# A change to a kernel

A Trainium2 kernel in raw Bass. Each change is traced through the code before it is run; then its result is given, and at the end why.

## The inputs

The reference program's inputs, by name, type and shape:

~~~text
L0_attn_x: float32 [2, 2048, 128]
L0_attn_W_in: float32 [642, 128]
L0_attn_conv_w: float32 [384, 1, 4]
L0_attn_conv_b: float32 [384]
L0_attn_A_log: float32 [2]
L0_attn_dt_bias: float32 [2]
L0_attn_D_skip: float32 [2]
L0_attn_W_out: float32 [128, 256]
L0_ffn_w_gate: float32 [128, 8]
L0_ffn_w_noise: float32 [128, 8]
L0_ffn_Wd: float32 [8, 128, 64]
L0_ffn_bd: float32 [8, 64]
L0_ffn_Wu: float32 [8, 64, 128]
L0_ffn_bu: float32 [8, 128]
L1_attn_W_q: float32 [128, 128]
L1_ffn_router_w: float32 [8, 128]
L1_ffn_w1: float32 [8, 512, 128]
L1_ffn_b1: float32 [8, 512]
L1_ffn_w2: float32 [8, 128, 512]
L1_ffn_b2: float32 [8, 128]
~~~

## The kernel

This version passes the check below. Parts that the changes do not touch are left out, as marked.

~~~python
from contextlib import ExitStack
import concourse.bass as bass
from concourse import mybir
F32 = mybir.dt.float32
F32R = mybir.dt.float32r
I32 = mybir.dt.int32
U32 = mybir.dt.uint32
ALU = mybir.AluOpType
ACT = mybir.ActivationFunctionType
AX = mybir.AxisListType
P = 128
TILE = 512
CH = TILE // P
NT = 8
NB = 2
NCHUNK = NT * CH
H = 2
N = 64
TAPS = 4
HIST = TAPS - 1
NE = 8
M0 = 4
FT = 4
EPS = 1e-5
SERIES = 9
T = NT // NB * TILE
TC = T // P
BLK = 512
NCAP = T // BLK
NBK = 2 * T // BLK + NE - 1
BIAS = FT + 1
ROW = P + 2
NROW = NE * NCAP + NBK - NE
C_ID, C_TRI, C_ONE, C_REV = 0, P, 2 * P, 3 * P
# ... lines 35 to 40 left out
class Steps:
    def __init__(self, sem, per):
        self.sem, self.per = sem, per
# ... lines 44 to 48 left out
    def wait(self, eng, back=0):
        eng.wait_ge(self.sem, self.base + self.k - back)
# ... lines 51 to 54 left out
    def end(self):
        assert self.k == self.per, (self.sem, self.k, self.per)
def weave(*parts):
    parts = list(parts)
    while parts:
        for p in list(parts):
            if next(p, parts) is parts:
                parts.remove(p)
def advance(part, n):
    for _ in range(n):
        next(part, None)
# ... lines 66 to 96 left out
POOL_ROUND = (
# ... lines 98 to 101 left out
    (),
    ((MOE, 11, 3), (SSD, 5, 1), (FRONT, 4, 0)),
    ((SSD, 6, 1), (FRONT, 5, 0)),
# ... lines 105 to 113 stand in the diff
        if i == 0:
            after_first()
def in_round(table, i, b, stages):
# ... lines 117 to 125 left out
def build_kernel(nc, x, xT, W_inT, conv_w, conv_b, A_log, dt_bias, D_skip, W_outT, w_gate, WdT, bd,
                 Wu, bu, Wq, router_wT, w1T, w2T, bias, const, sel, pad, out, wd, xs_d, ys_d):
    ctx = ExitStack()
    with ctx:
        def sb(name, shape, dt=F32):
            return ctx.enter_context(nc.sbuf_tensor(name, shape, dt))
        def bank(name):
            return ctx.enter_context(nc.psum_tensor(name, [P, 512], F32))
        def sem(name):
            return ctx.enter_context(nc.semaphore(name))
# ... lines 136 to 140 left out
        small_sb = sb("small_sb", [P, 3, H])
        Wout_sb = sb("Wout_sb", [P, H, P])
# ... lines 143 to 150 left out
        ident = const_sb[:, C_ID:C_ID + P]
# ... lines 152 to 176 left out
        BC = [sb(f"BC{b}", [P, TILE]) for b in range(NB)]
        xs = [sb(f"xs{b}", [P, H, TILE]) for b in range(NB)]
        z2 = [sb(f"z2{b}", [P, H, TILE]) for b in range(NB)]
# ... lines 180 to 182 left out
        E = sb("E", [P, H, CH, P])
        Cs = sb("Cs", [N, H, TILE])
        xdt = sb("xdt", [P, H, CH, P])
# ... lines 186 to 191 left out
        x1 = [sb(f"x1{b}", [P, CH, P]) for b in range(NB)]
        x1T = sb("x1T", [P, TILE])
        x1T_hi, x1T_lo = sb("x1T_hi", [P, TILE], F32R), sb("x1T_lo", [P, TILE], F32R)
        h0 = sb("h0", [P, M0, TILE])
# ... lines 196 to 201 left out
        stats = {k: (sb(f"bn{k}", [P, CH, 6]), sb(f"mv{k}", [P, CH, 2]), sb(f"rstd{k}", [P, CH]))
                 for k in ("ln1", "ln2", "ln4")}
        shift = {k: sb(f"shift{k}", [P, CH]) for k in ("ln1", "ln2", "ln4")}
# ... lines 205 to 223 left out
        pos = [sb(f"pos{b}", [P, 2, TC], U32) for b in range(NB)]
# ... lines 225 to 230 left out
        kb = [sb(f"kb{b}", [P, NBK]) for b in range(NB)]
        bmul = sb("bmul", [P, NBK, BIAS, NE])
        bsel = [sb(f"bsel{b}", [P, NBK, BIAS]) for b in range(NB)]
# ... lines 234 to 249 stand in the diff
        LATE = NT - 2
        s_first = sem("s_first")
        s_in0 = sem("s_in0")
# ... lines 253 to 276 left out
        s_state = Steps(sem("s_state"), 1 + CH * H)
        s_yd, s_yg = sem("s_yd"), sem("s_yg")
        s_ln = {k: (Steps(sem(f"s_{k}"), (2 * CH if k == "ln4" else 1) + CH + (CH - 1)),
                    sem(f"s_{k}v"), sem(f"s_{k}r")) for k in ("ln1", "ln2", "ln4")}
        s_norm = {k: sem(f"s_{k}n") for k in ("ln1", "ln2", "ln4")}
# ... lines 282 to 289 left out
        s_x2T, s_G = sem("s_x2T"), sem("s_G")
# ... lines 291 to 303 left out
        s_did0, s_did = sem("s_did0"), sem("s_did")
        s_xt, s_xehi, s_xelo = sem("s_xt"), sem("s_xehi"), sem("s_xelo")
        s_up, s_relu, s_hhi, s_hlo, s_down = (sem(n) for n in
# ... lines 307 to 314 stand in the diff
            pe.matmul(dst, a_hi, b_hi, start=start, stop=False)
            pe.matmul(dst, a_hi, b_lo, start=False, stop=False)
            return pe.matmul(dst, a_lo, b_hi, start=False, stop=stop)
        @block.sync
        def _(sp_):
# ... lines 320 to 337 left out
            def tile(t, b):
# ... lines 339 to 347 left out
                if t >= 1:
                    sp_.wait_ge(s_ln["ln1"][0].sem, s_ln["ln1"][0].per * (t - 1) + 1)
                sp_.dma_start(x_sb[:], x[:, CH * t:CH * (t + 1), :]).then_inc(s_x, 16)
            for t in range(NT):
                tile(t, t % NB)
                lo, hi = t % 4 * NROW // 4 * BLK, (t % 4 + 1) * NROW // 4 * BLK
# ... lines 354 to 371 stand in the diff
                              wd[bass.ds(e, 1), :, :].rearrange("o p q -> (o p) q")).then_inc(s_stage[n % 2], 16)
            def back(u):
                b, i = divmod(u, NT // NB)
# ... lines 375 to 401 stand in the diff
            bn, mv, _ = stats[k]
            if t >= 1:
                dve.wait_ge(s_ln[k][2], 4 * t)
# ... lines 405 to 409 left out
            for c in range(CH):
                st.wait(dve, back=CH - 1)
                ins = nc.vector.bn_aggr(mv[:, c, :], bn[:, c, :])
                if c == CH - 1:
                    ins.then_inc(s_ln[k][1], 1)
# ... lines 415 to 418 left out
        def ln_pool(pool, k, t):
            bn, mv, rstd = stats[k]
            L, r, per = nc.gpsimd, s_ln[k][2], 4
            pool.wait_ge(s_ln[k][1], t + 1)
            if t >= 1:
                pool.wait_ge(s_norm[k], t)
            L.tensor_scalar(rstd[:], mv[:, :, 1], EPS, None, ALU.add).then_inc(r, 1)
            L.tensor_scalar(shift[k][:], mv[:, :, 0], -1.0, None, ALU.mult).then_inc(r, 1)
            pool.wait_ge(r, per * t + 1)
            L.tensor_tensor(rstd[:], rstd[:], half[:], ALU.pow).then_inc(r, 1)
            pool.wait_ge(r, per * t + 3)
            L.tensor_tensor(shift[k][:], shift[k][:], rstd[:], ALU.mult).then_inc(r, 1)
        def ln_act(act, k, t, x):
            act.wait_ge(s_ln[k][2], 4 * (t + 1))
            for c in range(CH):
                ins = nc.scalar.activation(x[:, c, :], x[:, c, :], ACT.Identity,
                                           scale=stats[k][2][:, c:c + 1], bias=shift[k][:, c:c + 1])
            ins.then_inc(s_norm[k], 1)
# ... lines 437 to 484 left out
        def router_act(act, t):
            act.wait_ge(s_ra.sem, s_ra.per * t + 12)
# ... lines 487 to 587 left out
        def sorter_act(act, b):
            act.wait_ge(s_rb.sem, s_rb.per * b + R_EXP2)
            nc.scalar.activation(e2[:], dd[:], ACT.Exp).then_inc(s_rbexp, 1)
            act.wait_ge(s_rb.sem, s_rb.per * b + R_GZ)
            nc.scalar.activation(gz[:], gz[:], ACT.Exp).then_inc(s_rbexp, 1)
        @block.tensor
        def _(pe):
# ... lines 595 to 608 left out
            def ssd(t, b, k):
                if k < H:
# ... lines 611 to 616 left out
                    for c in range(CH):
                        mm = pe.transpose(ps4[3][:, c, :], xs[b][:, h, c * P:(c + 1) * P], ident)
                    mm.then_inc(s_ssd, 1)
# ... lines 620 to 623 left out
                    else:
                        if t >= 3:
                            pe.wait_ge(s_G, t - 2)
                        if t >= 1:
                            pe.wait_ge(s_state.sem, s_state.per * t)
                    pe.matmul(ps[(2, 5)[h]][:, :], ones, dAU[:, h, :, :], start=True, stop=True
                              ).then_inc(s_ssd, 1)
                elif k == 2:
                    pe.wait_ge(s_xdt, 2 * t + 2)
                    for c in range(CH):
                        mm = pe.transpose(ps4[3][:, c, 0:N], BC[b][0:N, c * P:(c + 1) * P],
                                          ident[0:N, 0:N])
                    mm.then_inc(s_ssd, 1)
                    pe.wait_ge(s_C0, 16 * (t + 1))
                    if t >= 1:
                        pe.wait_ge(s_ln["ln1"][0].sem, s_ln["ln1"][0].per * (t - 1) + LN_RES)
                    for c in range(CH):
                        q = slice(c * P, (c + 1) * P)
                        mm = pe.matmul(ps4[4][:, c, :], BC[b][0:N, q], C0[b][:, q], start=True, stop=True)
                    mm.then_inc(s_ssd, 1)
                elif k < 5:
# ... lines 645 to 648 left out
                    else:
                        pe.wait_ge(s_state.sem, s_state.per * t + 1 + CH)
                    for c in range(CH):
                        mm = pe.matmul(ps4[2][0:N, c, :], Bw[:, h, c, :], xdt[:, h, c, :],
                                       start=True, stop=True)
                    mm.then_inc(s_ssd, 1)
                elif k < 7:
# ... lines 656 to 658 left out
                    pe.wait_ge(s_state.sem, s_state.per * t + 1 + CH * (h + 1))
                    if h == 1:
                        pe.wait_ge(s_yd, 2 * t + 1)
                    else:
                        if t >= 1:
                            pe.wait_ge(s_yd, 2 * t)
                        if t >= 2:
                            pe.wait_ge(s_ln["ln2"][0].sem, s_ln["ln2"][0].per * (t - 2) + LN_RES)
# ... lines 667 to 669 left out
                    for c in range(CH):
                        mm = pe.matmul(ps4[5][:, c, :], state[:, h, c, :], Cs[:, h, c * P:(c + 1) * P],
                                       start=False, stop=c == CH - 1, skip_group_check=True)
                    mm.then_inc(s_ssd, 1)
                elif k == 7:
                    pe.wait_ge(s_yg, 2 * t + 2)
                    pe.wait_ge(s_M, 2 * t + 2)
                    if t >= 2:
                        pe.wait_ge(s_x2T, t - 1)
                    for c in range(CH):
                        for h in range(H):
                            mm = pe.matmul(ps4[4][:, c, :], yg[b][:, h, c * P:(c + 1) * P],
                                           Wout_sb[:, h, :], start=h == 0, stop=h == 1)
                    mm.then_inc(s_scan, 1)
            A, B, A4, B4 = ps[6], ps[7], ps4[6], ps4[7]
            def moe(t, b, k):
                if k == 1:
# ... lines 687 to 689 left out
                    for c in range(CH):
                        mm = pe.transpose(A4[:, c, :], x1[b][:, c, :], ident)
                    mm.then_inc(s_moe, 1)
                elif k == 2:
# ... lines 694 to 696 left out
                    for c in range(CH):
                        mm = pe.matmul(B[:, c * NE:(c + 1) * NE], x1T[:, c * P:(c + 1) * P], wgate_sb[:],
                                       start=True, stop=True)
                    mm.then_inc(s_moe, 1)
# ... lines 701 to 712 left out
                elif k == 6:
                    pe.wait_ge(s_ra.sem, s_ra.per * (t + 1))
                    pe.wait_ge(s_moeA, 6 * t + A_H2)
                    for c in range(CH):
                        mm = pe.transpose(A4[0:2 * NE, c, :], g16[:, c, :].bitcast(F32), ident)
                    mm.then_inc(s_moe, 1)
# ... lines 719 to 726 left out
                elif k in (9, 10):
# ... lines 728 to 730 left out
                    if t > LATE:
                        pe.wait_ge(s_x2T, t)
                    for c in (0, 1) if k == 9 else (2, 3):
# ... lines 734 to 737 left out
                        mm = pe.matmul(ps4[5][:, c, :], gT[:, q], bu_r[:, 1, :], start=False, stop=True)
                    if k == 10:
                        mm.then_inc(s_moeO, 1)
            def tail(t, b, k):
                if k == 1:
                    pe.wait_ge(s_norm["ln2"], t + 1)
                    pe.wait_ge(s_ln["ln1"][0].sem, s_ln["ln1"][0].per * min(t + 2, NT))
                    pe.wait_ge(s_M, 2 * min(t + 3, NT))
                    pe.wait_ge(s_state.sem, s_state.per * min(t + 3, NT))
                    if t < LATE:
                        for c in range(CH):
                            mm = pe.transpose(ps4[4][:, c, :], x2[:, c, :], ident)
                        mm.then_inc(s_tail, 1)
                    for c in range(CH):
                        mm = pe.matmul(ps[2 if t < LATE else 5][:, 0:P], x2[:, c, :], x2[:, c, :], start=c == 0,
                                       stop=c == CH - 1)
                    mm.then_inc(s_tail, 1)
                    if t >= LATE:
                        pe.wait_ge(s_G, t + 1)
                        for c in range(CH):
                            mm = pe.transpose(ps4[5][:, c, :], x2[:, c, :], ident)
                        mm.then_inc(s_tail, 1)
            def attention(b, bank, part):
                if part == 0:
                    pe.wait_ge(s_G, NT // NB * (b + 1))
                    pe.wait_ge(s_x2T, NT // NB * (b + 1))
# ... lines 764 to 774 left out
            def half(g, bank, lag):
                b, i = divmod(g, TC // 2)
# ... lines 777 to 780 left out
                for k in range(2):
                    c = 2 * i + k
                    u = NT // NB * b + c // CH
                    mm = pe.matmul(bank[:, k * (P + NE):(k + 1) * (P + NE)],
                                   x2T[:, u, (c % CH) * P:(c % CH + 1) * P], KR[b][:], start=True, stop=True)
                mm.then_inc(s_pre, 1)
            def ranks(b, bank):
                pe.wait_ge(s_rb.sem, s_rb.per * b + R_SUM)
# ... lines 789 to 795 left out
            def turn_x(n):
                pe.wait_ge(s_xg[n % 2], 16 * (n // 2 + 1))
                if n == 0:
                    pe.wait_ge(s_x2T, LATE)
                    pe.wait_ge(s_ln["ln1"][0].sem, s_ln["ln1"][0].per * NT)
# ... lines 801 to 821 stand in the diff
                if f == 0:
                    pe.wait_ge(s_xehi, n + 1)
                    pe.wait_ge(s_xelo, n + 1)
                    pe.wait_ge(s_stage[n % 2], 16 * (n // 2 + 1))
                if q == 0:
                    pe.wait_ge(s_rb.sem, s_rb.per)
                    pe.wait_ge(s_Bw, 2 * NT)
                if q >= RU:
                    pe.wait_ge(s_hhi, q + 1 - RU)
                r, st = slice(f * P, (f + 1) * P), stage[n % 2]
                mm3(pe, ps[up_bank[q % RU]][:, :], st[:, 0, r], st[:, 1, r], xe_hi[n % 2], xe_lo[n % 2]
                    ).then_inc(s_up, 1)
            def down(q):
                n, f = divmod(q, FT)
                pe.wait_ge(s_hhi, q + 1)
                if f == 0:
                    if n == 0:
                        pe.wait_ge(s_G, LATE)
                        pe.wait_ge(s_state.sem, s_state.per * NT)
# ... lines 841 to 844 left out
                r, st, i, dst = slice(f * P, (f + 1) * P), stage[n % 2], q % RH, ps[down_bank[n % 2]][:, :]
                pe.matmul(dst, st[:, 2, r], h1_hi[i], start=f == 0, stop=False)
# ... lines 847 to 864 stand in the diff
                    if q == QA + 1:
                        attention(1, ps[7], 1)
# ... lines 867 to 879 stand in the diff
                if i == NT and g < 4:
                    for k in (0, 1):
# ... lines 882 to 889 stand in the diff
                        f(*a)
                    ahead(i, g)
            def time_steps():
                pe.wait_ge(s_in0, 16 * 6)
                for n in range(NCHUNK):
                    mm = pe.matmul(ps[7][:, n * H:(n + 1) * H], xT_sb[:, n // CH, (n % CH) * P:(n % CH + 1) * P],
                                   Win_sb[:, 640:642], start=True, stop=True)
                mm.then_inc(s_p0["pe"], 1)
# ... lines 898 to 901 left out
                pe.matmul(ps[6][:, 0:H * NCHUNK], tri, flat, start=True, stop=True)
                pe.matmul(ps[5][:, 0:H * NCHUNK], ones, flat, start=True, stop=True).then_inc(s_p0["pe"], 1)
                pe.wait_ge(s_p0["act"], 4)
# ... lines 905 to 911 stand in the diff
            def split(t, b, k):
                if t == 1 and k == 0:
# ... lines 914 to 918 left out
                if t >= 1:
                    act.wait_ge(s_tap.sem, s_tap.per * t)
# ... lines 921 to 923 left out
            def front(t, b, k):
# ... lines 925 to 931 left out
                elif k < 5:
# ... lines 933 to 935 left out
                    S.activation(z2[b][:, k - 3, :], ps[(b + k) % 2][:, :], ACT.Tanh, scale=0.5
# ... lines 937 to 942 left out
                if 2 <= k < 5:
                    i = k - 2
                    act.wait_ge(s_tap.sem, s_tap.per * t + (TAPS - 1) * (i + 1))
# ... lines 946 to 957 left out
            def ssd(t, b, k):
                if k < H:
# ... lines 960 to 970 left out
                    S.activation(E[:, k, :, :], E[:, k, :, :], ACT.Exp, scale=-1.0).then_inc(s_exp, 1)
            A, B = ps[6], ps[7]
# ... lines 973 to 994 left out
            def tail(t, b, k):
                if k == 0:
                    ln_act(act, "ln2", t, x2)
                else:
                    act.wait_ge(s_tail, 2 * t + (1 if t < LATE else 2))
                    S.activation(x2T[:, t, :], ps[4 if t < LATE else 5][:, :], ACT.Copy).then_inc(s_x2T, 1)
# ... lines 1001 to 1007 left out
            def norm(g):
                b, i = divmod(g, TC // 2)
                act.wait_ge(s_ln3r, 4 * (g + 1))
                act.wait_ge(s_pev, g + 1)
                for k in range(2):
                    at = slice(2 * g + k, 2 * g + k + 1)
                    ins = S.activation(x3[b][:, 2 * i + k, 0:P], xp[:, g % 4, k, 0:P], ACT.Identity,
                                       scale=rstd3[:, at], bias=shift3[:, at])
                ins.then_inc(s_ln3n, 1)
            def split_x(n):
                act.wait_ge(s_xt, n + 1)
                if n == 0:
                    act.wait_ge(s_wst, 16 * NT)
                if n >= 2:
                    act.wait_ge(s_up, FT * (n - 1))
                S.activation(xe_hi[n % 2], ps[4][:, :], ACT.Copy).then_inc(s_xehi, 1)
            def out_y(n):
                b, j = divmod(n, NBK)
                act.wait_ge(s_down, FT * (n + 1))
                if n >= 2:
# ... lines 1028 to 1042 stand in the diff
                    if q >= RH:
                        act.wait_ge(s_hlo, q + 1 - RH)
                    S.activation(h1[q % RH], bank[:, :], ACT.Relu, bias=bsel[b][:, j, f:f + 1]
                                 ).then_inc(s_relu, 1)
                    if q >= RH:
# ... lines 1048 to 1069 stand in the diff
                        keep(2 * g + k, ps[k])
                if i == NT and 1 <= g < 5:
                    for k in (0, 1):
# ... lines 1073 to 1080 stand in the diff
                        f(*a)
                    ahead(i, g)
            def time_steps():
# ... lines 1084 to 1089 left out
                ps6v = ps[6][:, 0:H * NCHUNK].rearrange("p (n h) -> p n h", h=H)
                ps5v = ps[5][:, 0:H * NCHUNK].rearrange("p (n h) -> p n h", h=H)
# ... lines 1092 to 1094 left out
                S.activation(cols[:, :, :, K_REST], cols[:, :, :, K_REST], ACT.Exp).then_inc(s_p0["act"], 1)
                S.activation(cols[:, :, :, K_TOT], cols[:, :, :, K_TOT], ACT.Exp).then_inc(s_p0["act"], 1)
                act.wait_ge(s_in, 16 * 10)
# ... lines 1098 to 1104 stand in the diff
            p0 = Steps(s_p0chain, 0)
            p0.begin(0)
            def do(ins):
# ... lines 1108 to 1123 left out
            def taps(t, b, i):
# ... lines 1125 to 1129 left out
                for k in range(TAPS - 1):
                    if k:
                        s_tap.wait(dve)
                    s_tap.inc(V.scalar_tensor_tensor(out=a, in0=raw[:, i, k:k + TILE],
                                                     scalar=convw_sb[:, i, k:k + 1], in1=a,
                                                     op0=ALU.mult, op1=ALU.add))
# ... lines 1136 to 1138 left out
            def front(t, b, k):
                if 1 <= k < 4:
                    yield from taps(t, b, k - 1)
                if 3 <= k < 6:
# ... lines 1143 to 1145 left out
                    V.scalar_tensor_tensor(out=dst, in0=dst, scalar=1.0, in1=acc[:, i, :],
                                           op0=ALU.add, op1=ALU.mult).then_inc(s_conv, 1)
# ... lines 1148 to 1155 left out
            def ssd(t, b, k):
# ... lines 1157 to 1198 left out
                elif k < 7:
                    h = k - 5
                    dve.wait_ge(s_ssd, 10 * t + (S_Y0, S_Y1)[h])
                    V.scalar_tensor_tensor(out=yd[b][:, h, :], in0=xs[b][:, h, :],
                                           scalar=small_sb[:, 2, h:h + 1], in1=ps[5][:, :],
                                           op0=ALU.mult, op1=ALU.add).then_inc(s_yd, 1)
                    yield
                elif k == 8:
# ... lines 1207 to 1210 left out
                    if t >= 2:
                        dve.wait_ge(s_moe, 11 * (t - 2) + E_XT)
                        dve.wait_ge(s_ln["ln2"][0].sem, s_ln["ln2"][0].per * (t - 2) + LN_RES)
# ... lines 1214 to 1252 left out
            def tail(t, b, k):
                if k == 1:
                    dve.wait_ge(s_tail, 2 * t + (2 if t < LATE else 1))
                    V.tensor_tensor(G[t // (NT // NB)][:], G[t // (NT // NB)][:], ps[2 if t < LATE else 5][:, 0:P],
                                    ALU.add).then_inc(s_G, 1)
                    yield
            def attention(b, bank):
                dve.wait_ge(s_KIp, 2 * b + 1)
                V.tensor_tensor(KR[b][:, 0:P], bank[:, 0:P], ident, ALU.add)
                V.tensor_copy(Gr[:], bank[:, P:P + NE]).then_inc(s_Gr, 1)
                yield
            def attention2(b, bank):
                dve.wait_ge(s_KIp, 2 * b + 2)
                V.tensor_tensor(KR[b][:, P:P + NE], bank[:, P + NE:P + 2 * NE], rwc[:], ALU.add
                                ).then_inc(s_KI, 1)
                yield
            def stats3(g):
# ... lines 1270 to 1274 left out
                for k in range(2):
                    s_ln3.wait(dve, back=1)
# ... lines 1277 to 1291 left out
            def dest(n):
                b, j = divmod(n, NBK)
                dve.wait_ge(s_xg[n % 2], 16 * (n // 2 + 1))
# ... lines 1295 to 1306 stand in the diff
                dve.wait_ge(s_xt, n + 1)
                V.tensor_tensor(xe_lo[n % 2], ps[4][:, :], xe_hi[n % 2].bitcast(F32), ALU.subtract
                                ).then_inc(s_xelo, 1)
            def take_y(n):
                dve.wait_ge(s_yt, n + 1)
                if n >= RY:
# ... lines 1313 to 1319 stand in the diff
                for k in range(2):
                    at = slice(2 * g + k, 2 * g + k + 1)
                    ins = V.tensor_scalar(x3[b][:, 2 * i + k, 0:P], xp[:, g % 4, k, 0:P], rstd3[:, at], shift3[:, at],
                                          ALU.mult, ALU.add)
                ins.then_inc(s_ln3n, 1)
# ... lines 1325 to 1335 stand in the diff
                        if k == 1:
                            st.wait(dve, back=CH - 1)
                        st.inc(V.scalar_tensor_tensor(out=o[:, c, :], in0=y[:, k, c, :],
                                                      scalar=gate[b][:, k, at:at + 1],
                                                      in1=x3[b][:, at, 0:P] if k == 0 else o[:, c, :],
# ... lines 1341 to 1363 stand in the diff
                    if q == QA + 1:
                        weave(attention2(1, ps[7]))
                    if QA + 3 <= q < QA + 3 + TC // 2:
                        weave(stats3(TC // 2 + q - QA - 3))
                    if QA + 5 <= q < QA + 5 + TC // 2:
# ... lines 1369 to 1382 stand in the diff
                    yield from attention(0, ps[0])
                if (i, g) == (NT, 0):
# ... lines 1385 to 1388 left out
                if i == NT and 2 <= g < 6:
                    for k in (0, 1):
                        yield from logits3(2 * (g - 2) + k)
# ... lines 1392 to 1405 stand in the diff
                V.tensor_copy(sel_r[:], sel_sb)
                do(V.tensor_copy(bu_r[:, 0, :], bu_sb[:]))
# ... lines 1408 to 1412 left out
                raw_dt = ps[7][:, 0:H * NCHUNK].rearrange("p (n h) -> p n h", h=H)
                do(V.tensor_tensor(v_[:], raw_dt, small_sb[:, 1:2, :].to_broadcast([P, NCHUNK, H]), ALU.add))
# ... lines 1415 to 1417 left out
                do(V.tensor_scalar(s2[:], u_[:], 2.0, None, ALU.add))
# ... lines 1419 to 1422 left out
                for k in range(SERIES - 2, 0, -1):
                    do(V.scalar_tensor_tensor(out=q_[:], in0=q_[:], scalar=1.0 / (2 * k + 1), in1=s2[:],
                                              op0=ALU.add, op1=ALU.mult))
                do(V.tensor_scalar(q_[:], q_[:], 1.0, 2.0, ALU.add, ALU.mult))
                do(V.tensor_tensor(q_[:], q_[:], s_[:], ALU.mult))
                do(V.scalar_tensor_tensor(out=dtv[:], in0=v_[:], scalar=0.0, in1=q_[:], op0=ALU.max,
                                          op1=ALU.add))
                do(V.scalar_tensor_tensor(out=dA[:], in0=dtv[:], scalar=-1.0,
                                          in1=expA[:, :].unsqueeze(1).to_broadcast([P, NCHUNK, H]),
                                          op0=ALU.mult, op1=ALU.mult))
                dve.wait_ge(s_rwc, 1)
                V.scalar_tensor_tensor(out=rwc[:], in0=ps[4][:, 0:NE], scalar=-1.0 / P, in1=rw_sb[:],
                                       op0=ALU.mult, op1=ALU.add)
# ... lines 1436 to 1438 left out
                V.tensor_copy(cols[:, :, :, K_DA], dA[:]).then_inc(s_p0["dve"], 1)
                dve.wait_ge(s_prep, 1)
                dve.wait_ge(s_p0["act"], 4)
# ... lines 1442 to 1448 stand in the diff
        def _(pool):
            L = nc.gpsimd
            def split(t, b, k):
# ... lines 1452 to 1455 left out
                L.tensor_tensor(x_lo[b][:], xt, x_hi[b][:].bitcast(F32), ALU.subtract).then_inc(s_xlo, 1)
            def decays(t, b):
# ... lines 1458 to 1460 left out
                if t >= 2:
                    pool.wait_ge(s_exp, 2 * (t - 1))
                    pool.wait_ge(s_state.sem, s_state.per * (t - 1))
                L.tensor_copy(cur[b][:], cols[:, CH * t:CH * (t + 1), :, :]).then_inc(s_cur, 1)
                pool.wait_ge(s_cur, t + 1)
                for h in range(H):
                    if t >= 1:
                        pool.wait_ge(s_ssd, 10 * (t - 1) + (S_ROW0, S_ROW1)[h])
                    L.tensor_tensor(dAU[:, h, :, :], tri.unsqueeze(1).to_broadcast([P, CH, P]),
                                    cur[b][:, :, h, K_DA:K_DA + 1].to_broadcast([P, CH, P]), ALU.mult
                                    ).then_inc(s_dAU, 1)
            def parts(src, hi, lo, hisem, losem, n):
                L.tensor_copy(hi, src).then_inc(hisem, 1)
                pool.wait_ge(hisem, n)
                L.tensor_tensor(lo, src, hi.bitcast(F32), ALU.subtract).then_inc(losem, 1)
# ... lines 1476 to 1483 left out
            def ssd(t, b, k):
                if k < H:
                    h = k
                    pool.wait_ge(s_exp, 2 * t + h + 1)
                    L.affine_select(out=E[:, h, :, :], in_=E[:, h, :, :], compare_op=ALU.is_ge, fill=0.0,
# ... lines 1489 to 1491 left out
                    L.tensor_tensor(Cs[:, h, :], C0[b][:], Cs[:, h, :], ALU.mult).then_inc(s_Cs, 1)
                elif k in (5, 6):
# ... lines 1494 to 1496 left out
                    L.tensor_tensor(yg[b][:, h, :], yd[b][:, h, :], z2[b][:, h, :], ALU.mult
# ... lines 1498 to 1500 left out
            def moe(t, b, k):
                if k == 1:
# ... lines 1503 to 1505 left out
                    L.tensor_tensor(x1T_lo[:], x1T[:], x1T_hi[:].bitcast(F32), ALU.subtract
# ... lines 1507 to 1514 left out
            def norm3(g):
                at = slice(2 * g, 2 * g + 2)
                pool.wait_ge(s_ln3v, g + 1)
                L.tensor_scalar(rstd3[:, at], mv3[:, at, 1], EPS, None, ALU.add).then_inc(s_ln3r, 1)
                L.tensor_scalar(shift3[:, at], mv3[:, at, 0], -1.0, None, ALU.mult).then_inc(s_ln3r, 1)
                pool.wait_ge(s_ln3r, 4 * g + 1)
# ... lines 1521 to 1532 stand in the diff
                b = n // NBK
# ... lines 1534 to 1540 stand in the diff
                    for g in range(TC // 2):
                        if (QA + 4 + g) // FT == n:
# ... lines 1543 to 1552 stand in the diff
                for u in range(NT // NB, NT):
                    ln_pool(pool, "ln4", u)
            def ahead(i, g):
# ... lines 1556 to 1565 stand in the diff
                        f(*a)
                    ahead(i, g)
            rounds(round_, between)
            experts()
def layouts(i):
# ... lines 1571 to 1584 left out
    const[:, C_CAP:C_CAP + NE] = T * np.arange(NE) - 1
# ... lines 1586 to 1591 left out
    pad[:, P + 1] = T + np.arange(NROW * BLK)
    bias = np.concatenate([f["L1_ffn_b1"].reshape(NE, FT, P), f["L1_ffn_b2"].reshape(NE, 1, P)], 1)
# ... lines 1594 to 1620 left out
def kernel(**inputs):
# ... lines 1622 to 1627 left out
    for name, a in data.items():
        arrays[f"in_{name}"] = a
        args[name] = nc.dram_tensor(f"in_{name}", a.shape, mybir.dt.from_np(a.dtype), kind="ExternalInput").ap()
    args["out"] = nc.dram_tensor("out_x", (P, NCHUNK, P), F32, kind="ExternalOutput").ap()
    args["wd"] = nc.dram_tensor("w_split", (NE, P, 4 * TILE), F32).ap()
    args["xs_d"] = [nc.dram_tensor(f"x_sorted{b}", (NROW * BLK, ROW), F32).ap() for b in range(NB)]
    args["ys_d"] = [nc.dram_tensor(f"y_back{b}", (2 * T + NROW * BLK, P), F32).ap() for b in range(NB)]
# ... lines 1635 to 1638 left out
~~~

## The check

Each version is built for the chip and then run in the instruction-level simulator with its race detector on. The run must end, and the outputs must be finite and agree with the reference within bounds. A version can fail by a data race, a semaphore race, a deadlock, NaN or inf, wrong values, a read of memory that it has not written, or a refusal by the build. The simulator fills memory that was never written with NaN and refuses most reads of bytes that still belong to an earlier tile. The race detector takes semaphore waits and drains, with what follows from them, as order. Queue order serves between TensorE's matmuls and transposes, except in the row-tile case below; on another engine it does not order a compute instruction's write after an earlier compute instruction's read, whatever the distance. It also counts as data races, when nothing orders them, two engines on one PSUM bank and 32-partition quadrant, reads included; two matmuls from different row tiles of one tiling mode into one bank and quadrant; and two Pool instructions in which different Q7 cores both read or both write the same 16 partitions, the cores being counted from each operand's start partition. A wait on an engine's compute instruction covers its earlier compute instructions. Most reads of SBUF or PSUM bytes last written under another tensor's name are refused, padding included.

## Change 1, to the kernel above

~~~diff
--- before.py
+++ after.py
@@ -105,9 +105,8 @@
     ((FRONT, 6, 0),),
 )
 URGENT = ((MOE, 11), (SSD, 0), (SSD, 1), (SSD, 2), (SSD, 3), (SSD, 4), (SSD, 5), (SSD, 6), (TAIL, 1))
-QA = 10
+QA = 0
 QS = QA + 13
-HOOK = {(NT + 2, 1): 1, (NT + 2, 2): 1, (NT + 2, 3): 2, (NT + 2, 4): 2, (NT + 2, 5): 2, (NT + 2, 6): 2}
 def rounds(do, after_first):
     for i in range(NT + 3):
         do(i, i % 2)
@@ -234,16 +233,18 @@
         sched = [sb(f"sched{b}", [P, 2, NBK], I32) for b in range(NB)]
         xg = [sb(f"xg{b}", [P, CH, ROW]) for b in range(2)]
         stage = [sb(f"stage{b}", [P, 4, TILE], F32R) for b in range(2)]
-        RH, RU, RY, LAG = 4, 3, 4, 2
-        did, didf = [sb(f"did{b}", [P, CH], U32) for b in range(RY)], sb("didf", [P, CH])
+        RH, RU, RY, RD, LAG = 4, 3, 6, 8, 2
+        did, didf = [sb(f"did{b}", [P, CH], U32) for b in range(RD)], sb("didf", [P, CH])
         xe_hi, xe_lo = [wst[:, b, :] for b in range(2)], [wst[:, 2 + b, :] for b in range(2)]
         h1 = [acc[:, 0, :], acc[:, 1, :], raw[:, 0, 0:TILE], raw[:, 1, 0:TILE]]
         h1_hi = [x_hi[0][:], x_hi[1][:], Win_hi[:, 0:TILE], sb("h1_hi3", [P, TILE], F32R)[:]]
         h1_lo = [x_lo[0][:], x_lo[1][:], Win_lo[:, 0:TILE], sb("h1_lo3", [P, TILE], F32R)[:]]
         yT = [dAU[:, b, :, :].rearrange("p c q -> p (c q)") for b in range(2)]
-        ysb = [E[:, b, :, :] for b in range(2)] + [z2[0][:, h, :].rearrange("p (c q) -> p c q", c=CH) for h in range(H)]
-        yl = [v[:, :, :].rearrange("p k (c q) -> p k c q", c=CH) for v in xs]
-        o_sb = [xdt[:, b, :, :] for b in range(2)]
+        ysb = [E[:, b, :, :] for b in range(2)] + [v[:, h, :].rearrange("p (c q) -> p c q", c=CH)
+                                                 for v in z2 for h in range(H)]
+        yl = [v.rearrange("p k (c q) -> p k c q", c=CH) for v in
+              (xs[0][:, :, :], xs[1][:, :, :], h0[:, 0:2, :], h0[:, 2:4, :])]
+        o_sb = [xdt[:, b, :, :] for b in range(2)] + [v[:] for v in x1]
         ps = [bank(f"ps{i}") for i in range(8)]
         ps4 = [p[:, :].rearrange("p (c q) -> p c q", c=CH) for p in ps]
         up_bank, down_bank = (0, 1, 3), (2, 6)
@@ -307,8 +308,8 @@
                                               ("s_up", "s_relu", "s_hhi", "s_hlo", "s_down"))
         s_yT, s_yt, s_ysb = sem("s_yT"), sem("s_yt"), sem("s_ysb")
         s_ysc = [sem(f"s_ysc{b}") for b in range(RY)]
-        s_yl = [sem(f"s_yl{b}") for b in range(2)]
-        s_out = [sem(f"s_out{b}") for b in range(2)]
+        s_yl = [sem(f"s_yl{b}") for b in range(4)]
+        s_out = [sem(f"s_out{b}") for b in range(4)]
         block = ctx.enter_context(nc.Block())
         R_EXP2, R_GZ, R_SUM, R_POS, R_SCHED = 12, 13, 23, 29, 45
         def mm3(pe, dst, a_hi, a_lo, b_hi, b_lo, start=True, stop=True):
@@ -354,18 +355,20 @@
                 sp_.dma_start(xs_d[t // 4][lo:hi, :], pad[lo:hi, :]).then_inc(s_pad, 16)
             keep(NT - 1)
             sp_.wait_ge(s_wst, 16 * NT)
-            def load(n):
+            def load_x(n):
                 b, j = divmod(n, NBK)
                 if j == 0:
                     sp_.wait_ge(s_rb.sem, s_rb.per * b + R_SCHED)
                     sp_.wait_ge(s_scat, 16 * 2 * TC * (b + 1))
                 row = sp_.value_load(sched[b][0:1, 0, j:j + 1], min_val=0, max_val=NROW - 1)
-                e = sp_.value_load(sched[b][0:1, 1, j:j + 1], min_val=0, max_val=NE - 1)
                 if n >= 2:
                     sp_.wait_ge(s_xt, n - 1)
                     sp_.wait_ge(s_did, n - 1)
                 sp_.dma_start(xg[n % 2][:], xs_d[b].rearrange("(n p c) r -> n p c r", p=P, c=CH)[bass.ds(row, 1), :, :, :]
                               .rearrange("o p c r -> (o p) c r")).then_inc(s_xg[n % 2], 16)
+            def load_w(n):
+                b, j = divmod(n, NBK)
+                e = sp_.value_load(sched[b][0:1, 1, j:j + 1], min_val=0, max_val=NE - 1)
                 if n >= 2:
                     sp_.wait_ge(s_down, FT * (n - 1))
                 sp_.dma_start(stage[n % 2][:, :, :].rearrange("p k q -> p (k q)").bitcast(F32),
@@ -375,27 +378,36 @@
                 sp_.wait_ge(s_yg, 2 * NT)
                 for k in range(RY):
                     sp_.wait_ge(s_ysc[k], 16 * CH * (((b + 1) * NBK + RY - 1 - k) // RY))
-                if u >= 2:
-                    sp_.wait_ge(s_ln["ln4"][0].sem, s_ln["ln4"][0].per * (u - 2) + 2 * CH)
-                sp_.dma_start(yl[u % 2], ys_d[b][0:2 * T, :].rearrange("(s p c) q -> p s c q", s=2, p=P)
-                              [:, :, CH * i:CH * (i + 1), :]).then_inc(s_yl[u % 2], 16)
+                if u >= 4:
+                    sp_.wait_ge(s_ln["ln4"][0].sem, s_ln["ln4"][0].per * (u - 4) + 2 * CH)
+                sp_.dma_start(yl[u % 4], ys_d[b][0:2 * T, :].rearrange("(s p c) q -> p s c q", s=2, p=P)
+                              [:, :, CH * i:CH * (i + 1), :]).then_inc(s_yl[u % 4], 16)
             def store(u):
                 sp_.wait_ge(s_norm["ln4"], u + 1)
-                sp_.dma_start(out[:, CH * u:CH * (u + 1), :], o_sb[u % 2]).then_inc(s_out[u % 2], 16)
-            for n in range(NB * NBK):
-                load(n)
-                for u in range(NT // NB):
-                    if n == NBK + 4 + 2 * u:
-                        back(u)
-                    if n == NBK + 8 + 2 * u:
-                        store(u)
+                sp_.dma_start(out[:, CH * u:CH * (u + 1), :], o_sb[u % 4]).then_inc(s_out[u % 4], 16)
+            for b in range(NB):
+                last = NBK * (b + 1)
+                for n in range(NBK * b, last):
+                    if n % NBK == 0:
+                        load_x(n)
+                        load_x(n + 1)
+                        load_w(n)
+                    else:
+                        if n + 1 < last:
+                            load_x(n + 1)
+                        load_w(n)
+                    for u in range(NT // NB):
+                        if n == NBK + 6 + 2 * u:
+                            back(u)
+                        if n == NBK + 9 + 2 * u:
+                            store(u)
             for u in range(NT // NB, NT):
                 back(u)
-                if u > NT // NB:
-                    store(u - 1)
+            for u in range(NT // NB - 1, NT - 1):
+                store(u)
             store(NT - 1)
-            for k in range(2):
-                sp_.wait_ge(s_out[k], 16 * NT // 2)
+            for k in range(4):
+                sp_.wait_ge(s_out[k], 16 * NT // 4)
         LN_RES = 1
         def ln_stats(dve, k, t, src):
             st = s_ln[k][0]
@@ -801,21 +813,17 @@
                 else:
                     pe.wait_ge(s_xehi, n)
                     pe.wait_ge(s_xelo, n)
-                if n == 4:
-                    pe.wait_ge(s_ysb, 1)
                 for c in range(CH):
                     mm = pe.transpose(ps4[4][:, c, :], xg[n % 2][:, c, 0:P], ident)
                 mm.then_inc(s_xt, 1)
             def turn_y(n):
                 pe.wait_ge(s_yT, n + 1)
                 if n == 0:
-                    pe.wait_ge(s_xehi, 4)
-                    pe.wait_ge(s_xelo, 4)
+                    pe.wait_ge(s_x2T, NT)
                 else:
-                    pe.wait_ge(s_x2T, NT)
                     pe.wait_ge(s_ysb, n)
                 for c in range(CH):
-                    mm = pe.transpose(ps4[4 if n == 0 else 5][:, c, :], yT[n % 2][:, c * P:(c + 1) * P], ident)
+                    mm = pe.transpose(ps4[5][:, c, :], yT[n % 2][:, c * P:(c + 1) * P], ident)
                 mm.then_inc(s_yt, 1)
             def up(q):
                 n, f = divmod(q, FT)
@@ -847,18 +855,17 @@
                 pe.matmul(dst, st[:, 3, r], h1_hi[i], start=False, stop=False)
                 pe.wait_ge(s_hlo, q + 1)
                 pe.matmul(dst, st[:, 2, r], h1_lo[i], start=False, stop=f == FT - 1).then_inc(s_down, 1)
-            def experts():
-                last = NB * NBK * FT
-                turn_x(0)
-                turn_x(1)
-                up(0)
-                up(1)
-                yield
-                for q in range(last):
+            def experts(b):
+                first, last = NBK * FT * b, NBK * FT * (b + 1)
+                turn_x(NBK * b)
+                turn_x(NBK * b + 1)
+                up(first)
+                up(first + 1)
+                for q in range(first, last):
                     n, f = divmod(q, FT)
                     if q + LAG < last:
                         up(q + LAG)
-                    if f == 1 and n + 2 < NB * NBK:
+                    if f == 1 and n + 2 < NBK * (b + 1):
                         turn_x(n + 2)
                     if q == QA:
                         attention(1, ps[7], 0)
@@ -867,13 +874,11 @@
                     if QA + 2 <= q < QA + 2 + TC // 2:
                         half(TC // 2 + q - QA - 2, ps[7], 1)
                     down(q)
-                    if f == 2 and n >= 1:
+                    if f == 2 and n > NBK * b:
                         turn_y(n - 1)
                     if q == QS + 3:
                         ranks(1, ps[7])
-                    yield
-                turn_y(NB * NBK - 1)
-                yield
+                turn_y(NBK * (b + 1) - 1)
             def ahead(i, g):
                 if (i, g) in ((NT - 1, 6), (NT - 1, 7)):
                     attention(0, ps[0], g - 6)
@@ -882,8 +887,6 @@
                         half(2 * g + k, ps[k], 2)
                 if (i, g) == (NT, 7):
                     ranks(0, ps[0])
-                advance(expert, HOOK.get((i, g), 0))
-            expert = experts()
             def round_(i, b):
                 for g, calls in enumerate(in_round(PE_ROUND, i, b, (None, front, ssd, moe, tail))):
                     for f, *a in calls:
@@ -905,7 +908,8 @@
                 pe.wait_ge(s_prep, 1)
             pe.wait_ge(s_prep0, 1)
             rounds(round_, time_steps)
-            weave(expert)
+            for b in range(NB):
+                experts(b)
         @block.scalar
         def _(act):
             S = nc.scalar
@@ -1028,15 +1032,15 @@
                     act.wait_ge(s_yt, n - 1)
                 S.activation(yT[n % 2], ps[down_bank[n % 2]][:, :], ACT.Identity, bias=bsel[b][:, j, FT:FT + 1]
                              ).then_inc(s_yT, 1)
-            def experts():
-                split_x(0)
-                split_x(1)
-                yield
-                for q in range(NB * NBK * FT):
+            def experts(b):
+                first, last = NBK * FT * b, NBK * FT * (b + 1)
+                split_x(NBK * b)
+                split_x(NBK * b + 1)
+                for q in range(first, last):
                     n, f = divmod(q, FT)
-                    b, j = divmod(n, NBK)
+                    j = n - NBK * b
                     bank = ps[up_bank[q % RU]]
-                    if j == 0 and f == 0:
+                    if q == first:
                         act.wait_ge(s_rb.sem, s_rb.per * (b + 1))
                         act.wait_ge(s_conv, 3 * NT)
                     act.wait_ge(s_up, q + 1)
@@ -1048,22 +1052,18 @@
                         act.wait_ge(s_down, q + 1 - RH)
                     S.activation(h1_hi[q % RH], bank[:, :], ACT.Relu, bias=bsel[b][:, j, f:f + 1]
                                  ).then_inc(s_hhi, 1)
-                    if f == 0 and n >= 1:
+                    if f == 0 and j >= 1:
                         out_y(n - 1)
-                    if f == 2 and n + 2 < NB * NBK:
+                    if f == 2 and j + 2 < NBK:
                         split_x(n + 2)
                     if QA + 2 <= q < QA + 2 + TC // 2:
                         keep(TC // 2 + q - QA - 2, ps[7])
                     if q == QS + 1:
                         sorter_act(act, 1)
-                    u, at = divmod(n - NBK - 6, 2)
+                    u, at = divmod(n - NBK - 8, 2)
                     if 0 <= u < NT // NB and at == 0 and f == 2:
-                        ln_act(act, "ln4", u, o_sb[u % 2])
-                    yield
-                out_y(NB * NBK - 1)
-                for u in range(NT // NB, NT):
-                    ln_act(act, "ln4", u, o_sb[u % 2])
-                yield
+                        ln_act(act, "ln4", u, o_sb[u % 4])
+                out_y(NBK * (b + 1) - 1)
             def ahead(i, g):
                 if i == NT and g < 4:
                     for k in (0, 1):
@@ -1073,8 +1073,6 @@
                         norm(2 * (g - 1) + k)
                 if (i, g) == (NT, 6):
                     sorter_act(act, 0)
-                advance(expert, HOOK.get((i, g), 0))
-            expert = experts()
             def round_(i, b):
                 for g, calls in enumerate(in_round(ACT_ROUND, i, b, (split, front, ssd, moe, tail))):
                     for f, *a in calls:
@@ -1098,7 +1096,10 @@
                 act.wait_ge(s_prep, 1)
             act.wait_ge(s_prep0, 1)
             rounds(round_, time_steps)
-            weave(expert)
+            for b in range(NB):
+                experts(b)
+            for u in range(NT // NB, NT):
+                ln_act(act, "ln4", u, o_sb[u % 4])
         @block.vector
         def _(dve):
             V = nc.vector
@@ -1295,12 +1296,12 @@
                 dve.wait_ge(s_rb.sem, s_rb.per * (b + 1))
                 if n >= 1:
                     dve.wait_ge(s_did, n)
-                if n >= RY:
-                    dve.wait_ge(s_ysc[n % RY], 16 * CH * (n // RY))
+                if n >= RD:
+                    dve.wait_ge(s_ysc[(n - RD) % RY], 16 * CH * ((n - RD) // RY + 1))
                 V.tensor_scalar(didf[:], xg[n % 2][:, :, P], kb[b][:, j:j + 1], float(T), ALU.not_equal, ALU.mult
                                 ).then_inc(s_did0, 1)
                 dve.wait_ge(s_did0, n + 1)
-                V.tensor_tensor(did[n % RY][:], didf[:], xg[n % 2][:, :, P + 1], ALU.add).then_inc(s_did, 1)
+                V.tensor_tensor(did[n % RD][:], didf[:], xg[n % 2][:, :, P + 1], ALU.add).then_inc(s_did, 1)
                 yield
             def low_x(n):
                 dve.wait_ge(s_xehi, n + 1)
@@ -1313,7 +1314,7 @@
                     dve.wait_ge(s_ysc[n % RY], 16 * CH * (n // RY))
                 if n == 0:
                     dve.wait_ge(s_scan, NT)
-                V.tensor_copy(ysb[n % RY], ps4[4 if n == 0 else 5]).then_inc(s_ysb, 1)
+                V.tensor_copy(ysb[n % RY], ps4[5]).then_inc(s_ysb, 1)
             def norm3(g):
                 b, i = divmod(g, TC // 2)
                 dve.wait_ge(s_ln3r, 4 * (g + 1))
@@ -1325,11 +1326,11 @@
                 yield
             def finish(u):
                 b, i = divmod(u, NT // NB)
-                st, y, o = s_ln["ln4"][0], yl[u % 2], o_sb[u % 2]
+                st, y, o = s_ln["ln4"][0], yl[u % 4], o_sb[u % 4]
                 st.begin(u)
-                dve.wait_ge(s_yl[u % 2], 16 * (u // 2 + 1))
-                if u >= 2:
-                    dve.wait_ge(s_out[u % 2], 16 * (u // 2))
+                dve.wait_ge(s_yl[u % 4], 16 * (u // 4 + 1))
+                if u >= 4:
+                    dve.wait_ge(s_out[u % 4], 16 * (u // 4))
                 for k in range(2):
                     for c in range(CH):
                         at = CH * i + c
@@ -1341,23 +1342,22 @@
                                                       op0=ALU.mult, op1=ALU.add))
                         yield
                 yield from ln_stats(dve, "ln4", u, o)
-            def experts():
+            def experts(b):
                 sort = sorter_dve(dve, 1, ps[7])
                 done = None
-                low_x(0)
-                low_x(1)
-                yield
-                for q in range(NB * NBK * FT):
+                for n in (NBK * b, NBK * b + 1):
+                    low_x(n)
+                    weave(dest(n))
+                for q in range(NBK * FT * b, NBK * FT * (b + 1)):
                     n, f = divmod(q, FT)
                     i = q % RH
                     dve.wait_ge(s_hhi, q + 1)
                     V.tensor_tensor(h1_lo[i], h1[i], h1_hi[i].bitcast(F32), ALU.subtract
                                     ).then_inc(s_hlo, 1)
-                    if f == 1:
-                        weave(dest(n))
-                    if f == 2 and n + 2 < NB * NBK:
+                    if f == 2 and n + 2 < NBK * (b + 1):
                         low_x(n + 2)
-                    if f == 3 and n >= 1:
+                        weave(dest(n + 2))
+                    if f == 3 and n > NBK * b:
                         take_y(n - 1)
                     if q == QA:
                         weave(attention(1, ps[7]))
@@ -1369,14 +1369,12 @@
                         weave(logits3(TC // 2 + q - QA - 5))
                         weave(norm3(TC // 2 + q - QA - 5))
                     advance(sort, {0: 7, 1: 6, 2: 4, 3: 6, 5: 6, 6: 7, 7: 7, 8: 6}.get(q - QS, 0))
-                    u, at = divmod(n - NBK - 5, 2)
+                    u, at = divmod(n - NBK - 7, 2)
                     if 0 <= u < NT // NB and at == 0:
                         if f == 0:
                             done = finish(u)
                         advance(done, (0, 6, 6, 5)[f])
-                    yield
-                take_y(NB * NBK - 1)
-                yield
+                take_y(NBK * (b + 1) - 1)
             sort0 = sorter_dve(dve, 0, ps[0])
             def ahead(i, g):
                 if (i, g) == (NT - 1, 7):
@@ -1392,14 +1390,12 @@
                 for _ in range({(NT, 6): 13, (NT, 7): 10, (NT + 1, 0): 12, (NT + 1, 1): 13, (NT + 1, 2): 2}.get((i, g), 0)):
                     next(sort0, None)
                     yield
-            expert = experts()
             def round_(i, b):
                 for g, calls in enumerate(in_round(DVE_ROUND, i, b, (None, front, ssd, moe, tail))):
                     urgent = [({front: FRONT, ssd: SSD, moe: MOE, tail: TAIL}[f], a[-1]) in URGENT
                               for f, *a in calls]
                     weave(*(f(*a) for (f, *a), u in zip(calls, urgent) if u))
                     weave(*(f(*a) for (f, *a), u in zip(calls, urgent) if not u), ahead(i, g))
-                    advance(expert, HOOK.get((i, g), 0))
             def time_steps():
                 dve.wait_ge(s_in, 16 * 10)
                 do(V.tensor_scalar(Wout_sb[:], Wout_sb[:], 0.5, None, ALU.mult))
@@ -1442,7 +1438,8 @@
                 V.tensor_tensor(cols[:, :, :, K_REST], cols[:, :, :, K_TOT], cols[:, :, :, K_CS], ALU.subtract
                                 ).then_inc(s_p0["dve"], 1)
             rounds(round_, time_steps)
-            weave(expert)
+            for b in range(NB):
+                experts(b)
             for u in range(NT // NB, NT):
                 weave(finish(u))
         @block.gpsimd
@@ -1521,12 +1518,13 @@
                 L.tensor_tensor(rstd3[:, at], rstd3[:, at], half[:, 0:2], ALU.pow).then_inc(s_ln3r, 1)
                 pool.wait_ge(s_ln3r, 4 * g + 3)
                 L.tensor_tensor(shift3[:, at], shift3[:, at], rstd3[:, at], ALU.mult).then_inc(s_ln3r, 1)
-            def scatter(b, c):
-                if c == 0:
+            def scatter(b, lo, hi):
+                if lo == 0:
                     pool.wait_ge(s_pad, 16 * 4 * (b + 1))
                     pool.wait_ge(s_ln3n, TC // 2 * (b + 1))
                     pool.wait_ge(s_rb.sem, s_rb.per * b + R_POS)
-                for k in range(2):
+                for i in range(lo, hi):
+                    c, k = divmod(i, 2)
                     L.indirect_dma_start(xs_d[b][:, :], bass.IndirectOffsetOnAxis(ap=pos[b][:, k, c:c + 1], axis=0),
                                          x3[b][:, c, :], None).then_inc(s_scat, 16)
             def put_y(n):
@@ -1534,7 +1532,7 @@
                 pool.wait_ge(s_ysb, n + 1)
                 pool.wait_ge(s_did, n + 1)
                 for c in range(CH):
-                    L.indirect_dma_start(ys_d[b][:, :], bass.IndirectOffsetOnAxis(ap=did[n % RY][:, c:c + 1], axis=0),
+                    L.indirect_dma_start(ys_d[b][:, :], bass.IndirectOffsetOnAxis(ap=did[n % RD][:, c:c + 1], axis=0),
                                          ysb[n % RY][:, c, :], None).then_inc(s_ysc[n % RY], 16)
             def experts():
                 for n in range(NB * NBK):
@@ -1543,10 +1541,9 @@
                             norm3(TC // 2 + g)
                     if n >= 1:
                         put_y(n - 1)
-                    if 8 <= n < 12:
-                        for c in range(4):
-                            scatter(1, 4 * (n - 8) + c)
-                    u, at = divmod(n - NBK - 5, 2)
+                    if 5 <= n < 13:
+                        scatter(1, 4 * (n - 5), 4 * (n - 4))
+                    u, at = divmod(n - NBK - 7, 2)
                     if 0 <= u < NT // NB and at == 0:
                         ln_pool(pool, "ln4", u)
                 put_y(NB * NBK - 1)
@@ -1556,10 +1553,9 @@
                 if i == NT and 1 <= g < 5:
                     for k in (0, 1):
                         norm3(2 * (g - 1) + k)
-                at = {(NT, 7): (0, 2), (NT + 1, 2): (2, 5), (NT + 1, 3): (5, 8), (NT + 1, 4): (8, 11),
-                      (NT + 1, 6): (11, 14), (NT + 1, 7): (14, 16)}.get((i, g), (0, 0))
-                for c in range(*at):
-                    scatter(0, c)
+                at = {(NT, 7): (0, 5), (NT + 1, 1): (5, 11), (NT + 1, 3): (11, 15), (NT + 1, 6): (15, 32)}.get((i, g))
+                if at:
+                    scatter(0, *at)
             def round_(i, b):
                 for g, calls in enumerate(in_round(POOL_ROUND, i, b, (split, front, ssd, moe, None))):
                     for f, *a in calls:
~~~

### Trace

1. The hunks in order.
   - QA goes 10→0, so QS goes 23→13. HOOK is removed.
   - RY is 6. RD=8 sizes `did`. `ysb[2..5]` are z2[0] and z2[1] halves. `yl` has four slots (xs0, xs1, two h0 halves). `o_sb` has four (two of xdt, x1[0], x1[1]). `s_yl` and `s_out` become four each.
   - SP: `load` splits into `load_x` and `load_w`. `back` and `store` use `%4` and new positions.
   - PE: `turn_x` loses its `s_ysb` wait. `turn_y(0)` moves from bank 4 to bank 5. `experts(b)` is a plain function, once per batch.
   - ACT and DVE: `experts(b)` likewise. `dest` runs two blocks ahead.
   - Pool: `scatter` takes DMA indices, and the positions move.

2. Constants: T=2048, TC=16, NBK=8+7=15, 30 blocks, q runs 0..119, batch 1 starting at q=60.

3. Is any `experts` still a generator that is called and never run? The PE, ACT and DVE bodies have no `yield`; the DVE ones go through `weave(...)` and `advance(...)`. `done` is None only until f==0 calls `finish(u)`, and `sort` in experts(1) is advanced by 0 because q-QS≥47. All bodies execute.

4. SP startup: load_x(0), load_x(1), load_w(0), then load_x(2), which waits s_xt≥1 and s_did≥1. PE turn_x(0) gives s_xt=1. DVE runs low_x(0), dest(0), and s_did=1 follows. turn_x(1) waits s_xehi and s_xelo at 1, both available. load_x(3) needs both at 2: dest(1) comes before the q loop. PE needs block n+2 at f==1 of n; its load sits behind load_w(n), which waits only s_down≥4(n-1). up(4n+4), issued at q=4n+2, needs load_w(n+1), which waits blocks up to n-1. No cycle.

5. Boundary: at n=14 only load_w(14). load_x(15) waits s_scat≥1024, s_xt≥14, s_did≥14. Pool scatters 4 DMAs at each n=5..12, 32 in all, with 32 from batch 0 (5+6+4+17): 64·16=1024. No pool step there needs block 15. PE ends with turn_y(14), ACT with out_y(14), DVE with take_y(14); out_y(14) needs s_down 60, turn_y(14) needs s_yT 15 and s_ysb 14 (take_y(13), DVE q=59). The chain moves forward.

6. QA=0: can attention and sort lock with the block work? PE q=0 does attention part 0 after turn_x and up; DVE q=0 writes h1_lo first, then attention. At q=1 part 1 and attention2. half(8) is at q=2, keep(8) at ACT q=2 after split_x(2), which needs s_xt 3 (turn_x(2), q=1) and s_up 4 (up(3), q=1). stats3(8+g) is at DVE q=3+g. Pool norm3(8..11) runs at n=1 before put_y(0), and 12..15 at n=2 after it. put_y(0) needs take_y(0) at DVE q=7, whose turn_y(0) is at PE q=6 after out_y(0) at ACT q=4. DVE norm3(12) is at q=9, after q=7. This holds.

7. Sort: DVE gives 7 steps at q=13 and 6 at q=14, reaching R_GZ=13; ACT sorter_act is at q=14, after h1_hi and split_x(5), which DVE q=14 wants. PE ranks at q=16 waits R_SUM=23, and 7+6+4+6=23 at DVE q=16, whose s_hhi 17 follows from up(16) at PE q=14. out_y(3) at ACT q=16 needs s_down 16, already given by down(15). Scatter(1) starts behind put_y(4), i.e. DVE q=23, past the sort.

8. Bank 7 at q=0 has fewer preceding `down` waits than at q=10. attention waits s_G≥8 and s_x2T≥8. x2T of tile 7 follows its ln2, fed by the expert output matmuls of moe k=9,10, which depend on the earlier A/B evacuations. The lines inside attention are partly left out; the printed waits already order the old users as far as shown.

9. Bank 5 for turn_y(0): the last earlier readers are ACT (x2T) and DVE (G) for t≥LATE. `pe.wait_ge(s_x2T, NT)` covers the ACT copy; tail waited `s_G, t + 1` before those transposes, covering DVE. Bank 4 is then used only by turn_x, guarded by s_xehi and s_xelo ≥ n, so the removed n==4 wait protected nothing that remains.

10. z2[1] as ysb[4], ysb[5]: the last reader is PE's k==7 matmul of tile 7, which reads `yg`, held in z2. take_y(0) waits s_scan≥NT, which that matmul raises; PE's k==7 waited s_yg 2t+2=16 before it, which covers Pool's write. take_y(4) follows on DVE. Closed. Slot reuse waits `s_ysc[n % RY]` at 64·(n//6): block 6 waits 64, right.

11. did ring: dest(8) waits s_ysc[0]≥64, put_y(0). dest(15) waits s_ysc[1]≥128, i.e. blocks 1 and 7, while put_y(13) may be in flight on that semaphore. Could block 13 fill the count? take_y(13) itself waited ≥128 before s_ysb released put_y(13), so the count was already there. dest(16) is the same with slot 2 and take_y(14). didf is protected by s_did≥n.

12. back(0) at n=21: the s_ysc target is 64·((20-k)//6), which is 3,3,3,2,2,2 blocks = 15. For b=1 each is (35-k)//6=5. Later increments come only after take_y saw the earlier ones. h0 as yl[2], yl[3]: s_ysc follows s_ysb, s_yt, s_yT, so every PE matmul, and the ACT and Pool work PE waited for, is behind. x1 as o_sb[2], o_sb[3]: finish(2) waits s_yl[2], same chain. All are views of one tensor each, so the names match.

13. Tail: finish(u) at n=22,24,26,28, ACT ln_act at 23,25,27,29, pool ln_pool at 22,24,26,28, store(0..2) at 24,26,28. store(3) would fall at n=30, outside the loop; the trailing `range(NT // NB - 1, NT - 1)` issues 3..6, then store(7). back(4) waits finish(0)'s 2·CH steps. finish(7) waits s_out[3]≥16, store(3), which comes after back(7) and needs only ACT's n=29. At n=24 SP blocks on store(0) with load_x(25) and load_w(24) already out, enough for ACT q=94. Final wait 16·8//4=32 is two stores each.

14. xe buffers at the boundary: split_x(16) waits s_up 60, block 14's ups, all issued. xg[0] for 16 waits s_xt 15. Growth is four [128,4] tensors and six semaphores, small.

15. Weighing: no unordered access or cycle was found. The riskiest new access is Pool's wait-ordered scatter from z2[1] and the DVE write into it, closed by `dve.wait_ge(s_scan, NT)`; next is bank 7 at q=0, resting on s_x2T≥8. What remains is hidden lines and possible aliases of h0 or x1. The forecast is that the version passes.

Verdict before the run: it passes the check (chance of passing: 80 in 100).

### Result

The version passed the check. It also gave the right result on a Trainium2 chip.

## Why change 1 passed

A near version failed with a data race:

~~~text
RaceCondition: Single-core race (core 0)
READ(x11) without proper synchronization with prior op WRITE(x11) which is Activation instruction #719, but this READ is only synchronized with Activation instructions through #718. The current op is SDMA packets on HWDGE queue of SP (qSPDynamicHW) engines 0,1,2,3,4,5,6,7,8,9,10,11,12,13,14,15 (#139 on engine 0).
Prior Instruction I-5963 : ACT Activation wait:S[s_ln4r]>=16 out=[dt.float32@x11_set:[[512, 128], [1, 128]]] in=[dt.float32@x11_set:[[512, 128], [1, 128]], dt.float32@shiftln4_set:[[4, 128], [1, 1]], dt.float32@rstdln4_set:[[4, 128], [1, 1]], 0] func=ActivationFunctionType.Identity 
[cut]
~~~

From that version to this one:

~~~diff
--- before.py
+++ after.py
@@ -1065,6 +1065,4 @@
                         ln_act(act, "ln4", u, o_sb[u % 4])
                 out_y(NBK * (b + 1) - 1)
-                if b == 1:
-                    ln_act(act, "ln4", NT // NB - 1, o_sb[NT // NB - 1])
             def ahead(i, g):
                 if i == NT and g < 4:
@@ -1101,4 +1099,6 @@
             for b in range(NB):
                 experts(b)
+            for u in range(NT // NB, NT):
+                ln_act(act, "ln4", u, o_sb[u % 4])
         @block.vector
         def _(dve):
~~~

The change moves the layer-norm calls of the last four tiles on ScalarE out of `experts` to its end: `for u in range(NT // NB, NT):` with `ln_act(act, "ln4", u, o_sb[u % 4])`. The output path depends on exactly one such call per tile. `store(u)` has only `sp_.wait_ge(s_norm["ln4"], u + 1)`, a count that does not say which tile was normalised.

Here ScalarE handles u = 0..3 at n = 23, 25, 27, 29 and then u = 4..7, so `s_norm["ln4"]` reaches 4 only when tile 3 is final and 8 after tile 7.

The near version lacks the trailing loop and calls `ln_act(act, "ln4", NT // NB - 1, ...)` again after the n = 29 call. Its `4 * (t + 1)` is 16, already met. `store(3)` is released by the first call while the second rewrites `o_sb[3]`, which is `x1[1]`. The message fits: an Activation on `x11` waits `S[s_ln4r]>=16` as #719, while the SP DMA is ordered only through #718. Activation #719 belongs to the second call, because the wait of `store(3)` for a count of 4 already covers every write of the first. Its count would also stop at 5, leaving `store(5)` unfed (not run).

The rule comes from the message and the check: a DMA's read is ordered only after writes that the waits and drains of its issuing engine before it, with what follows from them, cover.

The trace in hindsight. The forecast was right. Step 13 was decisive: it placed the four in-loop `ln_act` calls at n = 23, 25, 27, 29, `store(0..2)` at 24, 26, 28 and `store(3)` in the trailing range, and all recount correctly. It passed over ScalarE's own trailing loop for u = 4..7, which the near version lacks, having a repeated call for tile 3 instead, so the one-increment-per-tile count was never closed for tiles 4 to 7.

The counts of steps 6, 7, 11 and 12 also recount: sort 7+6+4+6 = 23, `dest(15)` waiting for 128, and `back(0)` covering 15 blocks.

Step 8 rested on left-out lines for bank 7. Step 15's doubts about hidden lines and aliases of `h0` or `x1` are settled for the simulator by the pass; the correct chip run shows no harm there.

To carry over. When normalisation calls move between a loop and its tail, list every tile each engine handles and check that each gets exactly one call. A store that waits on a bare count is released by that count, and a repeated call then writes the buffer under the DMA.
